# Filler matmuls on TensorE around the router and before the first chunk of the expert phases

A Trainium2 kernel in raw Bass, reviewed for correctness before it was run.

## The reference

~~~python
import numpy as np
import jax
import jax.numpy as jnp
def _softmax(x, axis=-1):
    return jax.nn.softmax(x, axis=axis)
def _gelu(x):
    return jax.nn.gelu(x, approximate=True)
def _silu(x):
    return jax.nn.silu(x)
def _sigmoid(x):
    return jax.nn.sigmoid(x)
def _layernorm(x, axis=-1, eps=1e-05):
    m = jnp.mean(x, axis=axis, keepdims=True)
    v = jnp.var(x, axis=axis, keepdims=True)
    return (x - m) / jnp.sqrt(v + eps)
def _scatter_add(tgt, idx, src, axis=0):
    return tgt.at[idx].add(src)
def _segment_sum(src, seg, n):
    return jax.ops.segment_sum(src, seg, n)
kernel_name = 'mk_xattn_ffn_d2_seqx_r4_fcbc5c'
def setup_inputs(seed: int=0):
    np.random.seed(seed)
    _w = jnp.asarray
    def _rec_inputs():
        import jax
        import jax.numpy as jnp
        _rk = jax.random.key(seed)
        x = 0.002226 + 0.9996 * jax.random.normal(jax.random.fold_in(_rk, 1), (4, 512, 256), jnp.float32)
        _lenS = 512 - jax.random.randint(jax.random.fold_in(_rk, 7), (4,), 0, max(1, 512 // 4) + 1, jnp.int32)
        _lenS2 = 1601 - jax.random.randint(jax.random.fold_in(_rk, 8), (4,), 0, max(1, 1601 // 4) + 1, jnp.int32)
        _ctx_1024P = jax.random.normal(jax.random.fold_in(_rk, 11), (4, 16, 256), jnp.float32)
        _ctx_1024c = jax.random.dirichlet(jax.random.fold_in(_rk, 511), 0.3 * jnp.ones((16,), jnp.float32), (4, 1601))
        _ctx_1024t = jnp.einsum('bsk,bkd->bsd', _ctx_1024c, _ctx_1024P)
        _ctx_1024t = _ctx_1024t * jax.lax.rsqrt(jnp.mean(jnp.square(_ctx_1024t)) + 1e-12) * 0.953939
        ctx_1024 = -0.000125008 + 0.999885 * (_ctx_1024t + 0.3 * jax.random.normal(jax.random.fold_in(_rk, 611), (4, 1601, 256), jnp.float32))
        return (x, ctx_1024)
    x, ctx_1024 = _rec_inputs()
    def _L0_xattn_setup():
        import jax, jax.numpy as jnp
        import numpy as np
        B, M, N, DIM, DH, H = (8, 1024, 64, 256, 128, 8)
        INNER = DH * H
        EPS = 1e-05
        def _layernorm(x, g, b):
            mu = jnp.mean(x, axis=-1, keepdims=True)
            var = jnp.var(x, axis=-1, keepdims=True)
            return (x - mu) * jax.lax.rsqrt(var + EPS) * g + b
        key = jax.random.key(seed)
        ks = jax.random.split(key, 8)
        sd = 0.02
        return {'x': jax.random.normal(ks[0], (B, M, DIM), jnp.float32), 'latents': jax.random.normal(ks[1], (B, N, DIM), jnp.float32), 'gamma_media': jnp.ones((DIM,), jnp.float32), 'beta_media': jnp.zeros((DIM,), jnp.float32), 'gamma_lat': jnp.ones((DIM,), jnp.float32), 'beta_lat': jnp.zeros((DIM,), jnp.float32), 'Wq': jax.random.normal(ks[2], (DIM, INNER), jnp.float32) * sd, 'bq': jnp.zeros((INNER,), jnp.float32), 'Wkv': jax.random.normal(ks[3], (DIM, 2 * INNER), jnp.float32) * sd, 'bkv': jnp.zeros((2 * INNER,), jnp.float32), 'Wo': jax.random.normal(ks[4], (INNER, DIM), jnp.float32) * sd, 'bo': jnp.zeros((DIM,), jnp.float32)}
    _L0_xattn_all = _L0_xattn_setup()
    _L0_xattn_in = {k: v for k, v in _L0_xattn_all.items() if k in ('gamma_media', 'beta_media', 'gamma_lat', 'beta_lat', 'Wq', 'bq', 'Wkv', 'bkv', 'Wo', 'bo')}
    del _L0_xattn_all
    def _L0_ffn_setup():
        import jax, jax.numpy as jnp
        import numpy as np
        TOP_K = 2
        CAPACITY_FACTOR = 1.0
        key = jax.random.key(seed)
        ks = jax.random.split(key, 4)
        sl, bs, hs, ffn, E = (512, 8, 256, 1024, 8)
        x = jax.random.normal(ks[0], (sl, bs, hs), dtype=jnp.float32)
        w_router = jax.random.normal(ks[1], (hs, E), dtype=jnp.float32) * 0.02
        w1 = jax.random.normal(ks[2], (E, hs, ffn), dtype=jnp.float32) * 0.02
        w2 = jax.random.normal(ks[3], (E, ffn, hs), dtype=jnp.float32) * 0.02
        bias = jnp.zeros((1, 1, hs), dtype=jnp.float32)
        return {'x': x, 'w_router': w_router, 'w1': w1, 'w2': w2, 'bias': bias}
    _L0_ffn_all = _L0_ffn_setup()
    _L0_ffn_in = {k: v for k, v in _L0_ffn_all.items() if k in ('w_router', 'w1', 'w2', 'bias')}
    del _L0_ffn_all
    def _L1_xattn_setup():
        import jax, jax.numpy as jnp
        import numpy as np
        NUM_HEADS = 8
        def _split_heads(x, h):
            b, n, c = x.shape
            return x.reshape(b, n, h, c // h).transpose(0, 2, 1, 3)
        key = jax.random.key(seed)
        ks = jax.random.split(key, 5)
        B, N, K, C = (16, 1024, 64, 256)
        return {'img_fea': jax.random.normal(ks[0], (B, N, C), dtype=jnp.float32), 'aud_fea': jax.random.normal(ks[1], (B, K, C), dtype=jnp.float32), 'Wq': jax.random.normal(ks[2], (C, C), dtype=jnp.float32) * 0.02, 'Wk': jax.random.normal(ks[3], (C, C), dtype=jnp.float32) * 0.02, 'Wv': jax.random.normal(ks[4], (C, C), dtype=jnp.float32) * 0.02, 'aq': 1, 'sigmoid': 0, 'softmax': 1}
    _L1_xattn_all = _L1_xattn_setup()
    _L1_xattn_in = {k: v for k, v in _L1_xattn_all.items() if k in ('Wq', 'Wk', 'Wv')}
    del _L1_xattn_all
    def _L1_ffn_setup():
        import jax, jax.numpy as jnp
        import numpy as np
        from jax import lax
        D = 256
        H = 1024
        E = 8
        TOPK = 2
        key = jax.random.key(seed)
        ks = jax.random.split(key, 7)
        s = 0.02
        return {'x': jax.random.normal(ks[0], (2, 512, D), dtype=jnp.float32), 'W1': jax.random.normal(ks[1], (E, D, H), dtype=jnp.float32) * s, 'b1': jnp.zeros((E, H), dtype=jnp.float32), 'W2': jax.random.normal(ks[2], (E, H, D), dtype=jnp.float32) * s, 'b2': jnp.zeros((E, D), dtype=jnp.float32), 'Wr': jax.random.normal(ks[3], (D, E), dtype=jnp.float32) * s, 'br': jnp.zeros((E,), dtype=jnp.float32)}
    _L1_ffn_all = _L1_ffn_setup()
    _L1_ffn_in = {k: v for k, v in _L1_ffn_all.items() if k in ('W1', 'b1', 'W2', 'b2', 'Wr', 'br')}
    del _L1_ffn_all
    return {'x': x, 'ctx_1024': ctx_1024, 'L0_xattn_gamma_media': _L0_xattn_in['gamma_media'], 'L0_xattn_beta_media': _L0_xattn_in['beta_media'], 'L0_xattn_gamma_lat': _L0_xattn_in['gamma_lat'], 'L0_xattn_beta_lat': _L0_xattn_in['beta_lat'], 'L0_xattn_Wq': _L0_xattn_in['Wq'], 'L0_xattn_bq': _L0_xattn_in['bq'], 'L0_xattn_Wkv': _L0_xattn_in['Wkv'], 'L0_xattn_bkv': _L0_xattn_in['bkv'], 'L0_xattn_Wo': _L0_xattn_in['Wo'], 'L0_xattn_bo': _L0_xattn_in['bo'], 'L0_ffn_w_router': _L0_ffn_in['w_router'], 'L0_ffn_w1': _L0_ffn_in['w1'], 'L0_ffn_w2': _L0_ffn_in['w2'], 'L0_ffn_bias': _L0_ffn_in['bias'], 'L1_xattn_Wq': _L1_xattn_in['Wq'], 'L1_xattn_Wk': _L1_xattn_in['Wk'], 'L1_xattn_Wv': _L1_xattn_in['Wv'], 'L1_ffn_W1': _L1_ffn_in['W1'], 'L1_ffn_b1': _L1_ffn_in['b1'], 'L1_ffn_W2': _L1_ffn_in['W2'], 'L1_ffn_b2': _L1_ffn_in['b2'], 'L1_ffn_Wr': _L1_ffn_in['Wr'], 'L1_ffn_br': _L1_ffn_in['br']}
def reference(x, ctx_1024, L0_xattn_gamma_media, L0_xattn_beta_media, L0_xattn_gamma_lat, L0_xattn_beta_lat, L0_xattn_Wq, L0_xattn_bq, L0_xattn_Wkv, L0_xattn_bkv, L0_xattn_Wo, L0_xattn_bo, L0_ffn_w_router, L0_ffn_w1, L0_ffn_w2, L0_ffn_bias, L1_xattn_Wq, L1_xattn_Wk, L1_xattn_Wv, L1_ffn_W1, L1_ffn_b1, L1_ffn_W2, L1_ffn_b2, L1_ffn_Wr, L1_ffn_br):
    import jax
    import jax.numpy as jnp
    def _L0_xattn_ref(x, latents, gamma_media, beta_media, gamma_lat, beta_lat, Wq, bq, Wkv, bkv, Wo, bo):
        import jax, jax.numpy as jnp
        import numpy as np
        B, M, N, DIM, DH, H = (8, 1024, 64, 256, 128, 8)
        INNER = DH * H
        EPS = 1e-05
        def _layernorm(x, g, b):
            mu = jnp.mean(x, axis=-1, keepdims=True)
            var = jnp.var(x, axis=-1, keepdims=True)
            return (x - mu) * jax.lax.rsqrt(var + EPS) * g + b
        b = x.shape[0]
        xn = _layernorm(x, gamma_media, beta_media)
        ln = _layernorm(latents, gamma_lat, beta_lat)
        q = ln @ Wq + bq
        kv_input = jnp.concatenate([xn, ln], axis=1)
        kv = kv_input @ Wkv + bkv
        k, v = jnp.split(kv, 2, axis=-1)
        def to_heads(t):
            return t.reshape(b, t.shape[1], H, DH).transpose(0, 2, 1, 3)
        q, k, v = (to_heads(q), to_heads(k), to_heads(v))
        q = q * DH ** (-0.5)
        sim = jnp.einsum('bhid,bhjd->bhij', q, k)
        attn = jax.nn.softmax(sim, axis=-1)
        out = jnp.einsum('bhij,bhjd->bhid', attn, v)
        out = out.transpose(0, 2, 1, 3).reshape(b, -1, INNER)
        return out @ Wo + bo
    def _L0_ffn_ref(x, w_router, w1, w2, bias):
        import jax, jax.numpy as jnp
        import numpy as np
        TOP_K = 2
        CAPACITY_FACTOR = 1.0
        sl, bs, hs = x.shape
        E = w_router.shape[1]
        xf = x.reshape(-1, hs)
        T = xf.shape[0]
        capacity = int(CAPACITY_FACTOR * TOP_K * T / E)
        scores = jax.nn.softmax(xf @ w_router, axis=-1)
        expert_weights, top_experts = jax.lax.top_k(scores, TOP_K)
        flat_e = top_experts.reshape(-1)
        flat_w = expert_weights.reshape(-1)
        N = flat_e.shape[0]
        order = jnp.argsort(flat_e, stable=True)
        bin_ids = flat_e[order]
        tpe = jnp.zeros((E,), jnp.int32).at[flat_e].add(1)
        starts = jnp.cumsum(tpe) - tpe
        offsets = jnp.arange(N) - starts[bin_ids]
        valid = offsets < capacity
        slot = jnp.where(valid, bin_ids * capacity + offsets, E * capacity)
        src = order // TOP_K
        xb = jnp.zeros((E * capacity + 1, hs), x.dtype).at[slot].set(xf[src])
        xb = xb[:-1].reshape(E, capacity, hs)
        h = jax.nn.gelu(jnp.einsum('ech,ehf->ecf', xb, w1))
        y = jnp.einsum('ecf,efh->ech', h, w2).reshape(E * capacity, hs)
        yv = jnp.where(valid[:, None], y[jnp.minimum(slot, E * capacity - 1)], 0.0)
        out = jnp.zeros((T, hs), x.dtype).at[src].add(flat_w[order][:, None] * yv)
        return out.reshape(sl, bs, hs) + bias
    def _L1_xattn_ref(img_fea, aud_fea, Wq, Wk, Wv, aq, sigmoid, softmax):
        import jax, jax.numpy as jnp
        import numpy as np
        NUM_HEADS = 8
        def _split_heads(x, h):
            b, n, c = x.shape
            return x.reshape(b, n, h, c // h).transpose(0, 2, 1, 3)
        if aq:
            query, key, value = (aud_fea, img_fea, img_fea)
        else:
            query, key, value = (img_fea, aud_fea, aud_fea)
        B, Nq, C = query.shape
        h = NUM_HEADS
        scale = (C // h) ** (-0.5)
        q = _split_heads(query @ Wq.T, h)
        k = _split_heads(key @ Wk.T, h)
        v = _split_heads(value @ Wv.T, h)
        attn = jnp.einsum('bhnd,bhmd->bhnm', q, k) * scale
        if sigmoid:
            attn = jax.nn.sigmoid(attn)
        if softmax:
            attn = jax.nn.softmax(attn, axis=-1)
        x = jnp.einsum('bhnm,bhmd->bhnd', attn, v)
        return x.transpose(0, 2, 1, 3).reshape(B, Nq, C)
    def _L1_ffn_ref(x, W1, b1, W2, b2, Wr, br):
        import jax, jax.numpy as jnp
        import numpy as np
        from jax import lax
        D = 256
        H = 1024
        E = 8
        TOPK = 2
        B, S, _ = x.shape
        xf = x.reshape(-1, D)
        logits = xf @ Wr + br
        topv, _ = lax.top_k(logits, TOPK)
        thresh = topv[:, TOPK - 1:TOPK]
        masked = jnp.where(logits >= thresh, logits, -jnp.inf)
        weights = jax.nn.softmax(masked, axis=-1)
        h = jax.nn.gelu(jnp.einsum('td,edh->eth', xf, W1) + b1[:, None, :], approximate=False)
        expert_out = jnp.einsum('eth,ehd->etd', h, W2) + b2[:, None, :]
        out = jnp.einsum('etd,te->td', expert_out, weights)
        return out.reshape(B, S, D)
    x = x + _L0_xattn_ref(ctx_1024, _layernorm(x, axis=-1), L0_xattn_gamma_media, L0_xattn_beta_media, L0_xattn_gamma_lat, L0_xattn_beta_lat, L0_xattn_Wq, L0_xattn_bq, L0_xattn_Wkv, L0_xattn_bkv, L0_xattn_Wo, L0_xattn_bo)
    x = x + _L0_ffn_ref(_layernorm(x, axis=-1), L0_ffn_w_router, L0_ffn_w1, L0_ffn_w2, L0_ffn_bias)
    x = x + _L1_xattn_ref(ctx_1024, _layernorm(x, axis=-1), L1_xattn_Wq, L1_xattn_Wk, L1_xattn_Wv, 1, 0, 1)
    x = x + _L1_ffn_ref(_layernorm(x, axis=-1), L1_ffn_W1, L1_ffn_b1, L1_ffn_W2, L1_ffn_b2, L1_ffn_Wr, L1_ffn_br)
    return x
_drawn_inputs = setup_inputs
def setup_inputs(seed=0):
    import zlib
    import numpy as np
    out = dict(_drawn_inputs(seed))
    spreads = {'L0_xattn_gamma_media': (1.0, 0.6),
     'L0_xattn_beta_media': (0.0, 0.452),
     'L0_xattn_gamma_lat': (1.0, 0.6),
     'L0_xattn_beta_lat': (0.0, 0.8),
     'L0_xattn_bq': (0.0, 0.8),
     'L0_xattn_bkv': (0.0, 0.1),
     'L0_xattn_bo': (0.0, 0.1),
     'L0_ffn_bias': (0.0, 0.1),
     'L1_ffn_b1': (0.0, 0.32),
     'L1_ffn_b2': (0.0, 0.1),
     'L1_ffn_br': (0.0, 0.1)}
    factors = {'L0_xattn_Wq': 8.0, 'L1_xattn_Wq': 6.436, 'L1_xattn_Wk': 6.583}
    for name, (base, spread) in spreads.items():
        noise = np.random.default_rng([zlib.crc32(name.encode()), seed]).standard_normal(out[name].shape)
        drawn = base * np.exp(spread * noise) if base else spread * noise
        out[name] = jnp.asarray(drawn.astype(out[name].dtype))
    for name, factor in factors.items():
        out[name] = (out[name] * factor).astype(out[name].dtype)
    return out
~~~

## The kernel before

This version passed the check below.

Parts that the change does not touch are left out, as marked.

~~~python
import itertools
from contextlib import ExitStack
import concourse.bass as bass
from concourse import mybir
F32 = mybir.dt.float32
F16 = mybir.dt.float16
BF16 = mybir.dt.bfloat16
ALU = mybir.AluOpType
ACT = mybir.ActivationFunctionType
AX = mybir.AxisListType
P = 128
B, S, D = 4, 512, 256
M = 1601
KC = D // P
NT = B * S // P
ST = S // P
MT = -(-M // P)
MR = M - (MT - 1) * P
WS = 16.0
EPS = 1e-5
H0, DH0 = 8, 128
J0 = S + M
JT0 = -(-J0 // P)
JR0 = J0 - (JT0 - 1) * P
INNER = H0 * DH0
# ... lines 26 to 47 left out
def attention0(nc, X, identf, io, xst, s_xst):
    KCH = chunks(J0)
    NK = len(KCH)
    NH = B * H0
    SCALE = DH0 ** -0.5 / (WS * WS)
    UNITS = [(j, j + 1) for j in range(0, JT0 - 1, 2)] + [(JT0 - 1,)]
    U = len(UNITS)
    LAG, RF, RP = 2, 3, 4
    NB = 3
    NOPEN = NB + 4
    TOP = U - 2
    SUM_AT = 2
    ON_POOL = {(4, 1), (5, 1), (6, 1)}
# ... lines 61 to 111 left out
    OPEN = opening()
    AT = [head_items(n) for n in range(NH)]
    CLOSE = [("S", NH - 1), ("O", NH - 1, 0), ("O", NH - 1, 1)]
    ALL = OPEN + [w for at in AT for unit in at for place in unit for w in place] + CLOSE
    IDX = {w: i for i, w in enumerate(ALL)}
    BANK = [i % NOPEN if i < len(OPEN) - 2 * NB else i % NB for i in range(len(ALL))]
    LAST = [max((j for j in range(max(0, i - 2 * NOPEN), i) if BANK[j] == BANK[i]), default=None) for i in range(len(ALL))]
    N_ACT = {"Q": 1, "K": 1, "V": 1, "T": 2, "O": 2, "M": 0, "L": 0, "S": 0, "B": 0, "R": 1}
    N_DVE = {"Q": 1, "K": 1, "V": 1, "T": 0, "O": 0, "M": 1, "L": 1, "S": 1, "B": 1, "R": 0}
    AH = list(itertools.accumulate(N_ACT[w[0]] for w in ALL))
    FR = list(itertools.accumulate(N_DVE[w[0]] for w in ALL))
    TORD = {w: i for i, w in enumerate(w for w in ALL if w[0] == "T")}
# ... lines 124 to 131 left out
    PER_POOL = len(ON_POOL)
    PER_DVE = JT0 - PER_POOL
# ... lines 134 to 146 left out
    SIZE = {"xs": ST, "xa": ST, "cs": MT, "ca": MT, "ln": ST, "ls": ST, "la": ST, "cn": MT, "sn": ST}
    CS1, CS2, CN1 = 4, 9, 4
    ORDER = [[("xs", 0), ("xa", 0), ("ln", 0), ("ls", 0), ("la", 0), ("cs", 0, CS1), ("sn", 0), ("cs", CS1, CS2),
              ("cs", CS2, MT), ("ca", 0), ("cn", 0, CN1), ("cn", CN1, MT)]]
    ORDER += [[(k, 0) for k in ("xs", "xa", "cs", "ca", "ln", "ls", "la", "cn", "sn")]] * (B - 1)
    NORMED = {}
# ... lines 153 to 159 left out
    RSTD = {(0, "x"): 1, (0, "l"): 2, (0, "c"): 3}
    for b in range(1, B):
        RSTD[b, "x"], RSTD[b, "c"], RSTD[b, "l"] = 3 * b + 1, 3 * b + 2, 3 * b + 3
    NORM_AT = {(0, 0): [("xs", 0, 4)], (0, 1): [("xa", 0, 4)],
# ... lines 164 to 168 left out
    RSTD_AT = {(1, 0): "x", (3, 0): "c", (3, 4): "l"}
    BIAS_AT = {(6, 1): 0, (6, 5): 1, (7, 1): 2, (7, 5): 3}
    STATS_AT = {(4, 4): 0, (4, 5): 1, (4, 6): 2, (4, 7): 3}
    Y_ADDED = {}
# ... lines 173 to 181 left out
    with ExitStack() as ctx:
        def sb(name, shape, dt):
            return ctx.enter_context(nc.sbuf_tensor("a_" + name, shape, dt))
        def pb(name, shape, dt=F32):
            return ctx.enter_context(nc.psum_tensor("a_" + name, shape, dt))
        used = []
        def sem(name):
            used.append(ctx.enter_context(nc.semaphore("a_" + name)))
# ... lines 190 to 844 left out
def experts(nc, X, identf, io, layer, yd, out, pool_sems, small, cleared, load_early=None, early_stats=None):
    E, F = 8, 1024
    FT = F // P
    T = B * S
    CH = 256
    IT = CH // P
    CAP = 2 * T // E
    NC = E * CAP // CH if layer == 0 else 2 * T // CH + E - 1
    PAIRS = (NC - 1) // 2
    HI = NC * IT
    ROW = D + E
    MAXC = T // CH
    TC = T // CH
    NTIE = E * TC
    FAR = 8192.0
# ... lines 860 to 862 left out
    GELU = ACT.Gelu_apprx_tanh if layer == 0 else ACT.Gelu
    NQ = NT // 4
    GI = KC * NQ
    PR = ring(FT, 4)
    HR = ring(FT, 3)
    PIECES = FT
    PH = PIECES // 2
    PS = KC * F // PH
    NLO = 4
    NB2 = 4
    NSMALL = 4 if layer else 2
    if layer:
        yd = out.rearrange("b s c -> (b s) c")
    with ExitStack() as ctx:
        tag = f"f{layer}_"
        def sb(name, shape, dt=F32):
            return ctx.enter_context(nc.sbuf_tensor(tag + name, shape, dt))
        def sem(name):
            return ctx.enter_context(nc.semaphore(tag + name))
# ... lines 882 to 898 left out
        LATE = 0 if early_stats is None else NT - ST
# ... lines 900 to 922 left out
        b1e = sb("b1e", [P, 2, FT])
        ones, upper = sb("ones", [P, P], F16), sb("upper", [P, P], F16)
        onef, warm = sb("onef", [P, 1]), sb("warm", [P, 1])
        revi = sb("revi", [P, E])
        lg, sh, ex, sc, sc2, eq, cand, wgt, wst = (
            sb(n, [P, NT, E]) for n in ("lg", "sh", "ex", "sc", "sc2", "eq", "cand", "wgt", "wst"))
        tot, tie = cand, sh
        sel = sb("sel", [P, NT + 1, E], F16)
        oh, at = sb("oh", [P, 2, NT, E]), sb("at", [P, 2, NT, E])
        if layer:
            m1, m2, f1, sm = (small[:, NT * i:NT * i + NT] for i in range(4))
        else:
            m1, m2, f1, sm = (sb(n, [P, NT]) for n in ("m1", "m2", "f1", "sm"))
        rs = sb("rs", [P, NT])
        pos, posi = sb("pos", [P, 2, NT]), sb("posi", [P, 2, NT], I32)
        lo, hi16 = sb("lo", [P, 2, NT]), sb("hi16", [P, 2, NT], F16)
        iloi, ihii, tidi, dmpi = sb("iloi", [P, P], I32), sb("ihii", [P, HI], I32), sb("tidi", [P, NT], I32), sb("dmpi", [P, IT], I32)
        ilo, ihi, tid, dmp = sb("ilo", [P, P], F16), sb("ihi", [P, HI], F16), sb("tid", [P, NT]), sb("dmp", [P, IT])
        void = sb("void", [P, NC, IT])
        gidx, sidx = sb("gidx", [P, HI], U32), sb("sidx", [P, HI], U32)
        table = sb("table", [1, NC], I32)
        xrow = nc.dram_tensor(tag + "xrow", (T + layer * CH, D), F32, kind="Internal").ap()
        wrow = nc.dram_tensor(tag + "wrow", (T + layer * CH, E), F32, kind="Internal").ap()
        psH = [ctx.enter_context(nc.psum_tensor(tag + f"psH{i}", [P, 512], F32)) for i in range(3)]
        psX = ctx.enter_context(nc.psum_tensor(tag + "psX", [P, 512], F32))
        psY = [ctx.enter_context(nc.psum_tensor(tag + f"psY{i}", [P, 512], F32)) for i in range(2 * IT)]
        ring4 = psH + [psX]
        psR = psY[2][:, 0:(NT + 1) * E].rearrange("p (t e) -> p t e", e=E)
        psI = psY[0][:, 0:HI]
        psC = psY[3][:, 0:E]
        s_const = sem("const")
        s_small = sem("small")
        s_w = [sem("w0"), sem("w1")]
        s_wh = sem("wh")
        s_wl = sem("wl")
        s_st = sem("st")
        s_mv = sem("mv")
        s_pool = sem("pool")
        s_rstd = sem("rstd")
        s_nt = sem("nt")
        s_tP = sem("tP")
        s_tH = sem("tH")
        s_tL = sem("tL")
        s_wr = sem("wr")
        s_cs = sem("cs")
        s_shift = sem("shift")
        s_lg = sem("lg")
        s_sh = sem("sh")
        s_ex = sem("ex")
        s_sel = sem("sel")
        s_rk = sem("rk")
        s_wst = sem("wst")
        s_hi = sem("hi")
        s_lo = sem("lo")
        s_id = sem("id")
        s_gidx = sem("gidx")
        s_sidx = sem("sidx")
        s_xst = sem("xst")
        s_wd = sem("wd")
        s_base = sem("base")
        s_done = sem("done")
        if layer:
            s_b1 = sem("b1")
            s_wgt = sem("wgt")
            s_tab = sem("tab")
            s_rest = sem("rest")
            s_wtP = sem("wtP")
            s_wtF = sem("wtF")
            s_wbP = sem("wbP")
            s_wbF = sem("wbF")
            s_fin = sem("fin")
            s_tied = sem("tied")
        class Loop:
            def __init__(self, name, per, xb):
                self.per = per
                self.xb = xb
                self.xP = sem(name + "xP")
                self.xH = sem(name + "xH")
                self.xL = sem(name + "xL")
                self.b1 = sem(name + "b1") if layer else None
                self.hP = sem(name + "hP")
                self.hH = sem(name + "hH")
                self.hF = sem(name + "hF")
                self.hL = sem(name + "hL")
                self.hU = sem(name + "hU")
                self.yF = sem(name + "yF")
        s_xb, s_ys, s_bst, s_xw = pool_sems
        main = Loop("m", 16 * IT, s_xb)
        loops = [main]
        if layer:
            ties = Loop("t", 16, [sem("txb0"), sem("txb1")])
            loops.append(ties)
        s_gate = sem("gate")
        s_yS = sem("yS")
        block = ctx.enter_context(nc.Block(no_gpsimd_drain=True))
        def pe_turn(pe, L, m, p):
            n = m * 2 + p
            pe.wait_ge(L.xb[p], m * L.per + L.per)
            pe.wait_ge(L.xL, n + 1)
            for k in range(KC):
                for u in range(IT):
                    ins = pe.transpose(psX[:, k * CH + u * P:k * CH + (u + 1) * P],
                                       xb[:, p, u, k * P:(k + 1) * P], identf[:, :])
            ins.then_inc(L.xP, 1)
        def hidden_slot(L, n, f):
            return (n * FT + f) % len(psH) if L is main else HR[f]
        def pe_hidden(pe, L, n, p, e, f):
            if L is main:
                if n * FT + f >= len(psH):
                    pe.wait_ge(L.hF, done(FT, n, f - len(psH)))
            else:
                dn, pf = before(HR, f)
                pe.wait_ge(L.hF, done(FT, n + dn, pf))
            ps = psH[hidden_slot(L, n, f)][:, 0:CH]
            for k in range(KC):
                ks = slice(k * F + f * P, k * F + (f + 1) * P)
                a, b_ = (w16[:, bass.ds(e, 1), part, ks].rearrange("p a f -> p (a f)") for part in (0, 1))
                pe.matmul(ps, a, xh[:, p, k, :], start=(k == 0), stop=False)
                pe.matmul(ps, a, xl[:, p, k, :], start=False, stop=False)
                ins = pe.matmul(ps, b_, xh[:, p, k, :], start=False, stop=(k == KC - 1))
            ins.then_inc(L.hP, 1)
        def pe_output(pe, L, n, p, e, f):
            ds = slice(f * D, (f + 1) * D)
            a, b_ = (w16[:, bass.ds(e, 1), part, ds].rearrange("p a d -> p (a d)") for part in (2, 3))
            if f == 0:
                pe.wait_ge(L.yF, n + 1)
            pe.wait_ge(L.hH, done(FT, n, f))
            for it in range(IT):
                y, h = psY[p * IT + it][:, 0:D], hh[:, PR[f], it * P:(it + 1) * P]
                pe.matmul(y, h, a, start=(f == 0), stop=False)
                pe.matmul(y, h, b_, start=False, stop=False)
            pe.wait_ge(L.hL, done(FT, n, f))
            for it in range(IT):
                y, h = psY[p * IT + it][:, 0:D], hl[:, PR[f], it * P:(it + 1) * P]
                ins = pe.matmul(y, h, a, start=False, stop=(f == FT - 1))
            ins.then_inc(L.hU, 1)
        def expert_of(pe, n):
            return pe.value_load(table[0:1, n:n + 1], min_val=0, max_val=E - 1)
        def pe_chunk(pe, L, m, p, experts_of, c, splits, last=False, e=None):
            n = m * 2 + p
            if experts_of is None:
                e, e_next = (min((n + i) * E // NC, E - 1) for i in range(2))
            elif L is not main:
                e, e_next = (pe.value_load(experts_of[0:1, bass.ds(c + (0 if last else i), 1)], min_val=0, max_val=E - 1)
                             for i in range(2))
            for f in range(2, FT):
                pe_hidden(pe, L, n, p, e, f)
                if f == 2 and splits and not layer and p == 0:
                    pe.wait_ge(s_wl, (m + 2) * PIECES)
                pe_output(pe, L, n, p, e, f - 2)
                if f == 3 and not last:
                    pe_turn(pe, L, m + p, 1 - p)
                if f == 4 and experts_of is not None and L is main:
                    e_next = e if last else expert_of(pe, n + 1)
            if not last:
                pe.wait_ge(L.xL, n + 3)
            if splits and layer:
                pe.wait_ge(s_wl, (n + 3) * PIECES)
            elif splits and p == 1:
                pe.wait_ge(s_wl, (m + 2) * PIECES + PH)
            for f in range(2):
                if not last:
                    pe_hidden(pe, L, n + 1, 1 - p, e_next, f)
                pe_output(pe, L, n, p, e, FT - 2 + f)
            return e_next
        def split_high(act, e, q):
            half, cs = q // PH, slice(q % PH * PS, (q % PH + 1) * PS)
            act.wait_ge(s_w[half], e * 16 + 16)
            act.nop(nofuse=True)
            w = w16[:, bass.ds(e, 1), 2 * half, cs].rearrange("p a f -> p (a f)")
            act.activation(w, stage[:, half, cs], ACT.Copy, scale=WS).then_inc(s_wh, 1)
        def split_low(v, e, q):
            half, cs = q // PH, slice(q % PH * PS, (q % PH + 1) * PS)
            v.wait_ge(s_wh, e * PIECES + q + 1)
            w = [w16[:, bass.ds(e, 1), 2 * half + part, cs].rearrange("p a f -> p (a f)") for part in (0, 1)]
            v.scalar_tensor_tensor(w[1], stage[:, half, cs], WS, w[0], ALU.mult, ALU.subtract).then_inc(s_wl, 1)
        def split_at(m, p, f):
            if layer:
                return [(m * 2 + p + 2, f)]
            return [(m + 1, p * PH + f // 2)] if f % 2 == 0 else []
        def act_turn(act, L, m, p):
            act.wait_ge(L.xP, m * 2 + p + 3)
            act.activation(xh[:, p, :, :].rearrange("p k t -> p (k t)"), psX[:, :], ACT.Copy).then_inc(L.xH, 1)
        def act_chunk(act, L, m, p, splits, last=False):
            n = m * 2 + p
            if layer:
                act.wait_ge(L.b1, n + 1)
# ... lines 1110 to 1152 left out
        LOOPS = ((0, (E - 2) // 2, True), ((E - 2) // 2, PAIRS, False)) if layer else ((0, PAIRS, True),)
        TAIL = range(2 * PAIRS, NC)
# ... lines 1155 to 1217 left out
        def _(g):
# ... lines 1219 to 1222 left out
            const(g.memset(mhalf[:, :], -0.5))
            const(g.memset(ones[:, :], 1.0))
            const(g.memset(onef[:, :], 1.0))
            const(g.memset(upper[:, :], 0.0))
            const(g.memset(sel[:, NT, :], 0.0))
            for e in range(E):
# ... lines 1229 to 1240 left out
            g.wait_ge(s_const, k[0])
            const(g.affine_select(out=upper[:, :], in_=upper[:, :], compare_op=ALU.is_ge, fill=1.0, base=0,
                                  pattern=[[-1, P]], channel_multiplier=1))
            const(g.iota(iloi[:, :], pattern=[[1, P]], base=0, channel_multiplier=0))
# ... lines 1245 to 1313 left out
                act.sem_inc(L.hF, FT)
                act.sem_inc(L.hH, FT)
            def normalize(q):
                act.wait_ge(s_shift, q + 1)
                act.nop(nofuse=True)
                for t in range(q * NT // 2, (q + 1) * NT // 2):
                    act.activation(xn[:, t, :], X[:, t, :], ACT.Identity, bias=shift[:, t:t + 1],
                                   scale=rstd[:, t:t + 1]).then_inc(s_nt, 1)
            act.wait_ge(s_small, 16 * NSMALL)
            act.activation(wrh[:, :, :], wr[:, :, :], ACT.Copy, scale=WS).then_inc(s_wr, 1)
            for i in range(GI):
                kk, q = i % KC, i // KC
                act.wait_ge(s_tP, i + 1)
                act.activation(xth[:, kk, q * 512:q * 512 + 512], ring4[i % 4][:, :], ACT.Copy).then_inc(s_tH, 1)
            def exponentials():
                act.wait_ge(s_sh, 1)
                act.activation(ex[:, :, :], sh[:, :, :], ACT.Exp).then_inc(s_ex, 1)
            normalize(0)
            if not layer:
                exponentials()
            normalize(1)
            for q in range(PH):
                split_high(act, 0, q)
            if layer:
                exponentials()
            for q in range(PH, PIECES):
                split_high(act, 0, q)
            if layer:
                for q in range(NQ):
                    act.wait_ge(s_wtP, q + 1)
                    act.activation(wt[:, 4 * q:4 * q + 4, :].rearrange("e t p -> e (t p)"), psH[q % 2][0:E, :],
                                   ACT.Copy).then_inc(s_wtF, 1)
                for i in range(NT // 2):
                    act.wait_ge(s_wbP, i + 1)
                    act.activation(wb[:, 2 * i:2 * i + 2, :].rearrange("p t c -> p (t c)"), psH[i % 3][:, :],
                                   ACT.Copy).then_inc(s_wbF, 1)
                    if i == NB2 - 1:
                        for q in range(PH):
                            split_high(act, 1, q)
            act.wait_ge(s_const, 3)
            act.activation(warm[:, :], onef[:, :], GELU)
            act_turn(act, main, 0, 0)
            if layer:
                for q in range(PH, PIECES):
                    split_high(act, 1, q)
            for first_m, last_m, splits in LOOPS:
                for m in range(first_m, last_m):
                    for p in range(2):
                        act_chunk(act, main, m, p, splits)
            for n in TAIL:
                act_chunk(act, main, n // 2, n % 2, False, last=n == NC - 1)
            if layer:
                act.wait_ge(s_tab, 2)
                found = act.value_load(flag[0:1, 0:1], min_val=0, max_val=T * E)
                with act.If(found > 0):
                    act.wait_ge(s_done, 1)
                    act_turn(act, ties, 0, 0)
                    with act.Fori(0, NTIE // 2) as m:
                        for p in range(2):
                            act_chunk(act, ties, m, p, False)
        @block.tensor
        def _(pe):
            for L in loops:
                pe.sem_inc(L.xP, 2)
                pe.sem_inc(L.hU, FT)
            for i in range(GI):
                kk, q = i % KC, i // KC
                if i >= 4:
                    pe.wait_ge(s_tL, i - 3)
                for u in range(4):
                    ins = pe.transpose(ring4[i % 4][:, u * P:(u + 1) * P], X[:, 4 * q + u, kk * P:(kk + 1) * P],
                                       identf[:, :])
                ins.then_inc(s_tP, 1)
            if layer:
                pe.wait_ge(s_small, 16 * NSMALL)
                pe.transpose(psY[1][:, 0:E * FT], b1r[:, :], identf[0:E * FT, 0:E * FT]).then_inc(s_b1, 1)
            pe.wait_ge(s_wr, 2)
            pe.wait_ge(s_const, 1)
            for kk in range(KC):
                for j, w in enumerate((wrh, wrl)):
                    ins = pe.matmul(psC, ones[:, :], w[:, kk, :], start=(kk == 0 and j == 0), stop=(kk == KC - 1 and j == 1))
            ins.then_inc(s_cs, 1)
            for t in range(NT):
                ts = slice(t * P, (t + 1) * P)
                if t % 4 == 0:
                    pe.wait_ge(s_tL, KC * (t // 4) + KC)
                for kk in range(KC):
                    for j, (a, w) in enumerate(((xth, wrh), (xth, wrl), (xtl, wrh))):
                        ins = pe.matmul(psY[0][:, t * E:(t + 1) * E], a[:, kk, ts], w[:, kk, :],
                                        start=(kk == 0 and j == 0), stop=(kk == KC - 1 and j == 2))
            ins.then_inc(s_lg, 1)
            pe.wait_ge(s_sel, 1)
            NR = NT + layer
            flat = sel[:, 0:NR, :].rearrange("p t e -> p (t e)")
            if not layer:
                pe.matmul(psR[:, 0:NR, :], ones[0:1, :], first[:, :, :], start=True, stop=False)
            pe.matmul(psR[:, 0:NR, :].rearrange("p t e -> p (t e)"), upper[:, :], flat, start=bool(layer), stop=False)
            for t in range(1, NR):
                ins = pe.matmul(psR[:, t:NR, :], ones[:, :],
                                sel[:, t - 1, :].unsqueeze(1).broadcast_to([P, NR - t, E]), start=False,
                                stop=(t == NR - 1))
            ins.then_inc(s_rk, 1)
            def pe_weighted_bias(i):
                if i >= 3:
                    pe.wait_ge(s_wbF, i - 2)
                for u in range(2):
                    ins = pe.matmul(psH[i % 3][:, u * D:(u + 1) * D], wt[:, 2 * i + u, :], b2[:, :], start=True, stop=True)
                ins.then_inc(s_wbP, 1)
            if layer:
                pe.wait_ge(s_wgt, 1)
                for q in range(NQ):
                    if q >= 2:
                        pe.wait_ge(s_wtF, q - 1)
                    for u in range(4):
                        ins = pe.transpose(psH[q % 2][0:E, u * P:(u + 1) * P], wgt[:, 4 * q + u, :], identf[:, :])
                    ins.then_inc(s_wtP, 1)
                pe.wait_ge(s_wtF, NQ)
                for i in range(NB2):
                    pe_weighted_bias(i)
            for i in range(2 * NT):
                q, t = i // NT, i % NT
                if layer and i == 2 * NT - 2 * NT // NLO:
                    pe_weighted_bias(NB2)
                pe.wait_ge(s_hi, q + 1)
                pe.wait_ge(s_lo, i // (2 * NT // NLO) + 1)
                ins = pe.matmul(psI, olo[:, q, t, :], ohi[:, q, t, :], start=(i == 0), stop=(i == 2 * NT - 1))
            ins.then_inc(s_id, 1)
            if layer:
                for i in range(NB2 + 1, NT // 2):
                    pe_weighted_bias(i)
                pe.wait_ge(s_wbF, NT // 2)
            pe_turn(pe, main, 0, 0)
            pe.wait_ge(main.xL, 2)
            pe.wait_ge(s_wl, PIECES + PH)
            for f in range(2):
                pe_hidden(pe, main, 0, 0, 0, f)
            if layer:
                pe.wait_ge(s_tab, 1)
                pe.wait_ge(s_wl, 2 * PIECES)
            e = expert_of(pe, 0) if layer else None
            for first_m, last_m, splits in LOOPS:
                for m in range(first_m, last_m):
                    for p in range(2):
                        e = pe_chunk(pe, main, m, p, table if layer else None, m * 2 + p, splits, e=e)
                if splits:
                    pe.wait_ge(s_wl, (E + 1) * PIECES)
            for n in TAIL:
                e = pe_chunk(pe, main, n // 2, n % 2, table if layer else None, n, False, last=n == NC - 1, e=e)
            if layer:
                pe.wait_ge(s_rest, 1)
                pe.wait_ge(main.yF, NC + 2)
                pe.matmul(psY[0][0:1, 0:1], onef[:, :], rest[:, :], start=True, stop=True).then_inc(s_rk, 1)
                pe.wait_ge(s_tab, 2)
                found = pe.value_load(flag[0:1, 0:1], min_val=0, max_val=T * E)
                with pe.If(found > 0):
                    pe.wait_ge(s_done, 1)
                    pe_turn(pe, ties, 0, 0)
                    pe.wait_ge(ties.xL, 2)
                    for f in range(2):
                        pe_hidden(pe, ties, 0, 0, 0, f)
                    with pe.Fori(0, NTIE // 2) as m:
                        for p in range(2):
                            pe_chunk(pe, ties, m, p, tie_e, m * 2 + p, False)
        @block.vector
        def _(v):
            v.sem_inc(s_wl, PIECES)
            for L in loops:
                v.sem_inc(L.xL, 1)
                v.sem_inc(L.hL, FT)
                v.sem_inc(L.yF, 2)
            v.sem_inc(s_yS, 2)
            ch = Chain(v, s_st)
            def op(ins):
                ch.step(ins)
                ch.wait()
            def stats(ts):
                for t in ts:
                    ch.step(v.bn_stats(stats_of(t), X[:, t, :]))
            def means(q):
                ch.wait()
                for t in range(q * NT // 2, (q + 1) * NT // 2):
                    ch.step(v.bn_aggr(mv[:, t, :], stats_of(t)))
                ch.wait()
                v.sem_inc(s_mv, 1)
            def shifts(q):
                ts = slice(q * NT // 2, (q + 1) * NT // 2)
                v.wait_ge(s_rstd, q + 1)
                op(v.scalar_tensor_tensor(shift[:, ts], mv[:, ts, 0], -1.0, rstd[:, ts], ALU.mult, ALU.mult))
                v.sem_inc(s_shift, 1)
            def turned_low(i):
                kk, q = i % KC, i // KC
                cs = slice(q * 512, q * 512 + 512)
                v.wait_ge(s_tH, i + 1)
                v.tensor_tensor(xtl[:, kk, cs], ring4[i % 4][:, :], xth[:, kk, cs], ALU.subtract).then_inc(s_tL, 1)
            def split_router():
                v.wait_ge(s_wr, 1)
                v.scalar_tensor_tensor(wrl[:, :, :], wr[:, :, :], WS, wrh[:, :, :], ALU.mult,
                                       ALU.subtract).then_inc(s_wr, 1)
            if early_stats is None:
                stats(range(0, NT // 2))
                means(0)
                turned_low(0)
                turned_low(1)
                split_router()
                stats(range(NT // 2, 3 * NT // 4))
                shifts(0)
                turned_low(2)
                turned_low(3)
                stats(range(3 * NT // 4, NT))
                means(1)
                for i in range(4, GI):
                    turned_low(i)
            else:
                v.wait_ge(s_early_st, LATE)
                stats(range(LATE, NT))
                means(0)
                turned_low(0)
                means(1)
                turned_low(1)
                split_router()
                shifts(0)
                for i in range(2, GI):
                    turned_low(i)
            shifts(1)
# ... lines 1538 to 1541 left out
            if layer:
                v.wait_ge(s_b1, 1)
                ch.step(v.tensor_copy(b1[:, :, :].rearrange("p e f -> p (e f)"), psY[1][:, 0:E * FT]))
                ch.step(v.tensor_copy(cf[:, :], ci[:, :]))
            def wide(t):
# ... lines 1547 to 1549 left out
            def first_of(src, mval, onehot):
# ... lines 1551 to 1553 left out
                op(v.tensor_tensor(onehot, along(revi), wide(f1), ALU.is_equal))
            products = psY[0][:, 0:NT * E].rearrange("p (t e) -> p t e", e=E)
            v.wait_ge(s_cs, 1)
            op(v.tensor_tensor(sc2[:, :, :], psC.unsqueeze(1).broadcast_to([P, NT, E]),
# ... lines 1558 to 1639 left out
            def take_rows(m, p):
                def take(n):
                    v.wait_ge(s_gate, n + 1)
                    v.wait_ge(s_yS, n + 1)
                    for it in range(IT):
                        ins = v.tensor_scalar(yb[:, p, it, :], psY[p * IT + it][:, 0:D], gate[:, p, it:it + 1], None, ALU.mult)
                    ins.then_inc(main.yF, 1)
                return take
# ... lines 1648 to 1674 left out
            if layer:
                v.wait_ge(s_rk, 2)
                op(v.tensor_copy(flag[:, :], psY[0][0:1, 0:1]))
                v.sem_inc(s_tab, 1)
                def take_ties(e, c, p):
                    def take(n):
                        v.wait_ge(ties.yF, n + 2)
                        for it in range(IT):
                            t = (c * 2 + p) * IT + it
                            xs = X[:, bass.ds(t, 1), :].rearrange("p a c -> p (a c)")
                            w = tie[:, bass.ds(t, 1), :].rearrange("p a e -> p (a e)")[:, bass.ds(e, 1)]
                            ins = v.scalar_tensor_tensor(xs, psY[p * IT + it][:, 0:D], w, xs, ALU.mult, ALU.add)
                        ins.then_inc(ties.yF, 1)
                    return take
# ... lines 1689 to 1705 left out
def attention1(nc, X, identf, io, xd, early, small, s_ys):
    H, DH = 8, 32
    G = H * DH // P
    HG = H // G
    JT, JR = MT, MR
    KCH = chunks(M)
    NK = len(KCH)
    NH = B * H
    SCALE = DH ** -0.5
    KR = 3 * DH + 1
    RESULTS = 2 * B * S // P // 2
    VC = 2 * DH + 1
    UNITS = [(j, j + 1) for j in range(0, JT - 1, 2)] + [(JT - 1,)]
    U = len(UNITS)
    NB = 3
    LAG, LATE, RF, RP = 4, 1, 4, 7
    ON_DVE = {(4, 1), (5, 1)}
    TOP = U - 1
    WHOLE = U - 1
    STACK = 6 * 16
# ... lines 1726 to 1742 left out
    MAXIMA = [(it, c) for c in range(NK - 1) for it in range(ST)]
    AHEAD = 3
    M_AT = [(5, 0), (5, 2), (6, 0), (0, 0), (0, 2), (0, 3), (1, 0), (1, 2), (2, 0), (2, 2), (2, 3), (3, 0)]
    PREP_AT = [(h, u, p) for h in range(6) for u, p in ((1, 1), (4, 1), (5, 1), (6, 1))]
    PREP_AT = [(h, u, p) for h, u, p in PREP_AT if (h, u) >= (0, LAG + 1)]
# ... lines 1748 to 1780 left out
    OPEN = opening()
    FIRST = [("M", 0, it, c) for it, c in MAXIMA] + [("L", 0), ("X", 0)]
    AT = [head_items(n) for n in range(NH)]
    ALL = OPEN + FIRST + [w for at in AT for unit in at for place in unit for w in place]
    IDX = {w: i for i, w in enumerate(ALL)}
    N_ACT = {"W": 1, "T": 1, "K": 1, "V": 1, "N": 1, "Q": 1, "M": 0, "L": 0, "X": 0}
    AH = list(itertools.accumulate(N_ACT[w[0]] - (w[0] == "V" and w[2] == WHOLE) for w in ALL))
# ... lines 1788 to 1798 left out
    PER_DVE = len(ON_DVE)
    PER_POOL = JT - 1 - PER_DVE
# ... lines 1801 to 1806 left out
    NORMED = {"xs": ST, "xa": 2 * ST, "nx": 3 * ST}
    NORM_AT = {(2, 0): ("xs", 0, ST), (2, 2): ("xa", 0, ST)}
    NORM_AT.update({(3, 1 + i): ("nx", i, i + 1) for i in range(ST)})
    RSTD_AT = (2, 5)
    NORM_FIRST = {6: "xs", 7: "xa", 9: "nx"}
    with ExitStack() as ctx:
        def sb(name, shape, dt=F32):
            return ctx.enter_context(nc.sbuf_tensor("c_" + name, shape, dt))
        def pb(name, shape):
            return ctx.enter_context(nc.psum_tensor("c_" + name, shape, F32))
        def sem(name):
            return ctx.enter_context(nc.semaphore("c_" + name))
# ... lines 1819 to 1842 left out
        mx = spare[:, P // 2:P // 2 + 2 * ST * NK].rearrange("p (a t c) -> p a t c", a=2, t=ST)
        ones = pl[0:2 * H, :, :, :].rearrange("p a b s -> p (a b s)")[:, 0:M]
        oned = nc.dram_tensor("c_oned", (2 * H * M,), F16, kind="Internal").ap()
        psA = [pb(f"psA{i}", [P, 512]) for i in range(NB)]
# ... lines 1847 to 1870 left out
        NCONST = 5
        @block.sync
        def _(sp):
# ... lines 1874 to 1897 left out
            for b in range(B):
                for c in range(1 if b == 0 else 2, NK):
                    load_context(b, c)
                    if (b, c) == (0, 2):
                        sp.wait_ge(s_const, 2)
                        sp.dma_start(oned.rearrange("(r m) -> r m", m=M), ones).then_inc(s_one, 16)
                        for one in s_ys:
                            sp.wait_ge(one, 16 * RESULTS)
# ... lines 1906 to 1917 left out
        def _(g):
            def rstds(b):
# ... lines 1920 to 1922 left out
                g.tensor_tensor(rstd[:, :], ve[:, :], mhalf[:, :], ALU.pow).then_inc(s_rstd, 1)
            for i, (t, val) in enumerate(((mhalf[:, :], -0.5), (ones, 1.0),
                                          (vst[:, :, :, :, 2 * DH:VC], WS), (vf[:, :, :, DH:2 * DH], 0.0),
                                          (vf[:, :, :, 2 * DH:VC], WS))):
# ... lines 1927 to 2310 left out
def build(nc, io, out, phases):
    with ExitStack() as ctx:
        X = ctx.enter_context(nc.sbuf_tensor("X", [P, NT, D], F32))
        identf = ctx.enter_context(nc.sbuf_tensor("identf", [P, P], F32))
        s_id = ctx.enter_context(nc.semaphore("s_id"))
        s_early = ctx.enter_context(nc.semaphore("s_early"))
        pool_sems = [([ctx.enter_context(nc.semaphore(f"f{l}_xb{p}")) for p in range(2)],
                      [ctx.enter_context(nc.semaphore(f"f{l}_ys{p}")) for p in range(2)],
                      ctx.enter_context(nc.semaphore(f"f{l}_bst")),
                      [ctx.enter_context(nc.semaphore(f"f{l}_xw{p}")) for p in range(2)]) for l in range(2)]
        sums = [nc.dram_tensor(f"f{l}_sums", (B * S + 2 * P, D), F32, kind="Internal").ap() for l in range(2)]
# ... lines 2322 to 2329 left out
        small = ctx.enter_context(nc.sbuf_tensor("small", [P, (NT - ST) * 6], F32))
        early_stats = (small[:, :].rearrange("p (t s) -> p t s", s=6), ctx.enter_context(nc.semaphore("s_stats")))
        if "A" in phases:
            cleared = attention0(nc, X, identf, io, *early_stats)
        with ExitStack() as two:
            wf = two.enter_context(nc.sbuf_tensor("c_wf", [P, 3, KC, D], F32))
            first = two.enter_context(nc.sbuf_tensor("c_cx0", [P, 4, D], F32))
# ... lines 2337 to 2348 left out
PHASES = "ABCD"
_INS = ['x', 'ctx_1024', 'L0_xattn_gamma_media', 'L0_xattn_beta_media', 'L0_xattn_gamma_lat', 'L0_xattn_beta_lat',
# ... lines 2351 to 2353 left out
def kernel(**inputs):
# ... lines 2355 to 2359 left out
    for name in _INS:
        a = np.ascontiguousarray(inputs[name])
        arrays[f"in_{name}"] = a
        io[name] = nc.dram_tensor(f"in_{name}", a.shape, F32, kind="ExternalInput").ap()
    out = nc.dram_tensor("out_0", (B, S, D), F32, kind="ExternalOutput").ap()
# ... lines 2365 to 2368 left out
~~~

## The change

The expert phases leave TensorE idle while the router picks experts and while the first chunk is gathered and split, so its clock gate falls back to half rate before the dense matmuls start. A helper, `pe_spin`, issues throwaway 128x128x128 fp16 matmuls of constants already in SBUF into the unused upper half of `psY[3]`. It is called 40 times after the logits, 40 or 72 times before the first `pe_turn`, and 12 times after it. Nothing reads the results, and no semaphore changes.

~~~diff
--- before.py
+++ after.py
@@ -1014,8 +1014,11 @@
             loops.append(ties)
         s_gate = sem("gate")
         s_yS = sem("yS")
         block = ctx.enter_context(nc.Block(no_gpsimd_drain=True))
+        def pe_spin(pe, times):
+            for i in range(times):
+                pe.matmul(psY[3][:, 256 + i % 2 * P:256 + i % 2 * P + P], ones[:, :], upper[:, :], start=True, stop=True)
         def pe_turn(pe, L, m, p):
             n = m * 2 + p
             pe.wait_ge(L.xb[p], m * L.per + L.per)
             pe.wait_ge(L.xL, n + 1)
@@ -1401,8 +1404,9 @@
                     for j, (a, w) in enumerate(((xth, wrh), (xth, wrl), (xtl, wrh))):
                         ins = pe.matmul(psY[0][:, t * E:(t + 1) * E], a[:, kk, ts], w[:, kk, :],
                                         start=(kk == 0 and j == 0), stop=(kk == KC - 1 and j == 2))
             ins.then_inc(s_lg, 1)
+            pe_spin(pe, 40)
             pe.wait_ge(s_sel, 1)
             NR = NT + layer
             flat = sel[:, 0:NR, :].rearrange("p t e -> p (t e)")
             if not layer:
@@ -1441,9 +1445,11 @@
             if layer:
                 for i in range(NB2 + 1, NT // 2):
                     pe_weighted_bias(i)
                 pe.wait_ge(s_wbF, NT // 2)
+            pe_spin(pe, 40 if layer else 72)
             pe_turn(pe, main, 0, 0)
+            pe_spin(pe, 12)
             pe.wait_ge(main.xL, 2)
             pe.wait_ge(s_wl, PIECES + PH)
             for f in range(2):
                 pe_hidden(pe, main, 0, 0, 0, f)
~~~

## The check

The check is the build for the chip, then a run in the instruction-level simulator with its race detector on. The run must end, and the outputs must be finite and agree with the reference within bounds. The ways it can end:

A. it passes
B. a data race: two accesses to the same memory (SBUF, PSUM or DRAM) that nothing orders, a PSUM bank conflict among them
C. a semaphore race: a wait that different increments can meet, or an increment or clear that is not ordered with a wait and can change what the wait sees
D. deadlock or hang: instructions wait on each other for ever, whether the build finds the cycle, the simulator stops, or the run times out
E. NaN or inf turns up in an output or on the way
F. wrong values: finite, but they differ from the reference by more than the check allows
G. a read of memory that was never written or still holds another tile's data, or an access out of bounds
H. the build refuses the kernel: no space, an operand or instruction that the hardware rules do not allow, or a check of the builder such as low-precision accumulation
I. the chip stops the program with an error

## The review, before the run

**psY[3], first spin (least trust).**
- `psC = psY[3][:, 0:E]` holds the router's column sums, 8 columns of that bank. `pe_spin` writes columns 256..511. The bytes are disjoint, but a [P, 512] fp32 tensor is exactly one 2 KiB bank, and both accesses cover all 128 partitions.
- VectorE reads `psC` after `v.wait_ge(s_cs, 1)`, in `v.tensor_tensor(sc2[:, :, :], psC.unsqueeze(1).broadcast_to(...)`.
- Before the first `pe_spin(pe, 40)`, TensorE has waited for `s_wr` 2, `s_const` 1 and, through the logits loop, `s_tL` up to KC*3+KC = 8.
- The eighth `s_tL` increment comes from `turned_low(GI - 1)`. In VectorE's program that precedes `shifts(1)`, and the `psC` read follows `shifts(1)`. So `s_tL` >= 8 says nothing about that read.
- `s_cs` runs from TensorE to VectorE and gives no back edge. The first back edge is `pe.wait_ge(s_sel, 1)`, which comes after the spin.
- So 40 matmul writes and one VectorE read of the same bank and quadrants are unordered. The Trainium skill's PSUM page says any two engines in one bank and quadrant collide even at disjoint columns, and that guarding must be by bank.
- Before the change, TensorE's next write to `psY[3]` was the output of chunk 1, well after `s_sel`.
- Timing may hide it. After the eighth `s_tL`, TensorE still has 4*2*3 = 24 small logits matmuls. VectorE has a [P, 8] shift, some unseen lines and, in layer 1, the `b1` and `cf` copies before it reads `psC`. The margin is short, and no wait enforces it.

**`upper` in the first spin.**
- GpSimd writes it twice: a memset, then `affine_select` after `g.wait_ge(s_const, k[0])`. It was previously first read after `s_sel`.
- Now it is read after only `s_const` >= 1, plus `s_rstd` >= 1 reached through `shifts(0)` and `turned_low(3)`. Whether the first rstd follows the `affine_select` in GpSimd's program lies in omitted lines. This is a second possible unordered pair.
- `ones` was already read by the column-sum matmul at this point, so it adds nothing new.

**Second and third spins.** Both follow `s_sel`, `s_hi` and `s_lo`, so VectorE has finished with `psC` and `upper` is complete. `psY[3]` is next written by TensorE itself for n=1, p=1, it=1, in program order. VectorE reads it later, for that chunk's output. Safe.

**Written-bits.** Each spin matmul has `start=True, stop=True`. It clears bits over the bank but not data, so `psC` keeps its values. The `psC` group is already closed. Chunk output begins with `start=(f == 0)`, so it does not accumulate onto spin results. `psI` is in `psY[0]`, `psR` in `psY[2]` and the `b1` transpose in `psY[1]`; none is touched.

**Semaphores and hang.** `pe_spin` has no wait and no increment. `s_lg` stays attached to the last logits matmul, and `ins` is reassigned before its next use. The `xL`, `wl` and `xP` counts are unchanged. The delay before `pe_turn` only postpones `xP`, and no engine needs to act on the spin for TensorE to proceed.

**Shapes and dtypes.** Both operands are [128, 128] F16. The output is 128 fp32 columns, 256..383 or 384..511, within the bank. K = M = 128, which is legal.

**Numerics.** Sums of 0/1 constants are finite and are never read. Routing and outputs would be unchanged if the reads are intact.

The likely failure is the unordered same-bank pair in `psY[3]`. A pass needs the detector to compare only bytes or actual overlap in time, and also needs `upper` to be ordered.

A 0.29, B 0.63, C 0.01, D 0.01, E 0.01, F 0.01, G 0.02, H 0.01, I 0.01

Forecast: B.

## The result

The version failed with a data race.

~~~text
PsumBankConflict: PSUM bank conflict (core 0): DVE READ(f0_psY3) and the earlier PE WRITE(f0_psY3) both use PSUM bank 7, partitions 0-31, and nothing orders them: the earlier instruction is PE instruction #7711 and engine DVE is only synchronized with PE instructions through #7608. Two engines may not access one 2048-byte PSUM bank within the same 32-partition quadrant at the same time, reads included and whether or not their bytes overlap (here partitions 0-127 on PE and 0-127 on DVE): the bank is one single-ported RAM per partition and the hardware does not arbitrate. On trn2 the NEFF runs to completion and NRT reports TRAINIUM_NC_ERROR_TYPE_PSUM_COLLISION (NRT_EXEC_COMPLETED_WITH_ERR, code 1004), a colliding read can return corrupted data and a colliding Activation or DVE write is mostly dropped; measured for every pairing of a PE write, an Activation read or write and a DVE read or write in one block, clean across quadrants and across banks. Order the two with a semaphore wait, or put them on different banks. (neuron-cc's scheduler fences such pairs, in a pass concourse does not run; Tile serializes the accesses to each PSUM bank.)
Prior Instruction I-22795 :  PE Matmult out=[dt.float32@f0_psY3_set+256:[[512, 128], [1, 128]]] in=[dt.float16@f0_upper_set:[[128, 128], [1, 128]], dt.float16@f0_ones_set:[[128, 128], [1, 128]]] start_tensor_calc=True stop_tensor_calc=True tile_size=(128, 128) tile_position=(0, 0) 
Current Instruction I-25156 : DVE TensorTensor wait:S[f0_cs]>=1 out=[dt.float32@f0_sc2_set:[[128, 128], [1, 128]]] in=[dt.float32@f0_psY3_set:[[512, 128], [0, 16], [1, 8]], dt.float32@f0_mv_set:[[32, 128], [2, 16], [0, 8]]] op=AluOpType.mult  update:S[f0_st]++1
~~~

## The repair

A later version passed the same check. Against the failing version:

~~~diff
--- before.py
+++ after.py
@@ -1009,21 +1009,21 @@
         s_xb, s_ys, s_bst, s_xw = pool_sems
         main = Loop("m", 16 * IT, s_xb)
         loops = [main]
         if layer:
             ties = Loop("t", 16, [sem("txb0"), sem("txb1")])
             loops.append(ties)
         s_gate = sem("gate")
         s_yS = sem("yS")
         block = ctx.enter_context(nc.Block(no_gpsimd_drain=True))
-        def pe_spin(pe, times):
+        def pe_spin(pe, bank, times):
             for i in range(times):
-                pe.matmul(psY[3][:, 256 + i % 2 * P:256 + i % 2 * P + P], ones[:, :], upper[:, :], start=True, stop=True)
+                pe.matmul(bank[:, i % 2 * P:i % 2 * P + P], ones[:, :], upper[:, :], start=True, stop=True)
         def pe_turn(pe, L, m, p):
             n = m * 2 + p
             pe.wait_ge(L.xb[p], m * L.per + L.per)
             pe.wait_ge(L.xL, n + 1)
             for k in range(KC):
                 for u in range(IT):
                     ins = pe.transpose(psX[:, k * CH + u * P:k * CH + (u + 1) * P],
                                        xb[:, p, u, k * P:(k + 1) * P], identf[:, :])
             ins.then_inc(L.xP, 1)
@@ -1399,19 +1399,19 @@
             for t in range(NT):
                 ts = slice(t * P, (t + 1) * P)
                 if t % 4 == 0:
                     pe.wait_ge(s_tL, KC * (t // 4) + KC)
                 for kk in range(KC):
                     for j, (a, w) in enumerate(((xth, wrh), (xth, wrl), (xtl, wrh))):
                         ins = pe.matmul(psY[0][:, t * E:(t + 1) * E], a[:, kk, ts], w[:, kk, :],
                                         start=(kk == 0 and j == 0), stop=(kk == KC - 1 and j == 2))
             ins.then_inc(s_lg, 1)
-            pe_spin(pe, 40)
+            pe_spin(pe, psX, 40)
             pe.wait_ge(s_sel, 1)
             NR = NT + layer
             flat = sel[:, 0:NR, :].rearrange("p t e -> p (t e)")
             if not layer:
                 pe.matmul(psR[:, 0:NR, :], ones[0:1, :], first[:, :, :], start=True, stop=False)
             pe.matmul(psR[:, 0:NR, :].rearrange("p t e -> p (t e)"), upper[:, :], flat, start=bool(layer), stop=False)
             for t in range(1, NR):
                 ins = pe.matmul(psR[:, t:NR, :], ones[:, :],
                                 sel[:, t - 1, :].unsqueeze(1).broadcast_to([P, NR - t, E]), start=False,
@@ -1440,21 +1440,21 @@
                     pe_weighted_bias(NB2)
                 pe.wait_ge(s_hi, q + 1)
                 pe.wait_ge(s_lo, i // (2 * NT // NLO) + 1)
                 ins = pe.matmul(psI, olo[:, q, t, :], ohi[:, q, t, :], start=(i == 0), stop=(i == 2 * NT - 1))
             ins.then_inc(s_id, 1)
             if layer:
                 for i in range(NB2 + 1, NT // 2):
                     pe_weighted_bias(i)
                 pe.wait_ge(s_wbF, NT // 2)
-            pe_spin(pe, 40 if layer else 72)
+            pe_spin(pe, psX, 40 if layer else 72)
             pe_turn(pe, main, 0, 0)
-            pe_spin(pe, 12)
+            pe_spin(pe, psY[3], 12)
             pe.wait_ge(main.xL, 2)
             pe.wait_ge(s_wl, PIECES + PH)
             for f in range(2):
                 pe_hidden(pe, main, 0, 0, 0, f)
             if layer:
                 pe.wait_ge(s_tab, 1)
                 pe.wait_ge(s_wl, 2 * PIECES)
             e = expert_of(pe, 0) if layer else None
             for first_m, last_m, splits in LOOPS:
~~~

## Why

**The fault.** `psC = psY[3][:, 0:E]` and the target of `pe_spin`, `psY[3][:, 256 + i % 2 * P:...]`, are different columns of one [P, 512] fp32 tensor. That tensor is exactly one 2048-byte bank, bank 7 in the message. Disjoint bytes do not help, because the rule goes by bank and 32-partition quadrant. Both accesses cover partitions 0-127.

**The order of events in layer 0.**
- TensorE closes the column sums and signals with `ins.then_inc(s_cs, 1)`.
- It then runs the logits: NT * KC * 3 = 16 * 2 * 3 = 96 matmuls. `pe_spin(pe, 40)` follows at once.
- VectorE finishes `turned_low` and `shifts(1)`, waits `v.wait_ge(s_cs, 1)`, and reads `psC` into `sc2`.

The wait on `s_cs` covers TensorE only up to the column sums. Nothing makes TensorE wait for VectorE's read before the spin. Its last wait on VectorE there is `s_tL` at KC * 3 + KC = 8, which comes from `turned_low(7)`, ahead of the read in VectorE's program. The next one, `pe.wait_ge(s_sel, 1)`, stands after the spin.

**The numbers in the message.** VectorE is synchronized through #7608 and the conflicting write is #7711, which is 103 later. That fits #7608 being the matmul that raises `s_cs`. The 96 logits matmuls fill most of the gap. Since 96 + 40 = 136 exceeds 103, the write lies in the first of the three `pe_spin` calls. Its offset `+256` means an even `i`. Which even `i` depends on whether waits have numbers of their own, and the evidence does not say.

**What the repair does.** `pe_spin` takes a bank, and the first call becomes `pe_spin(pe, psX, 40)`. This line removes the conflict. `psX` is `ring4[3]`, last used there by the transpose with i = 7. ScalarE's read of it raises `s_tH` to 8. VectorE's read follows that and raises `s_tL` to 8. TensorE has waited for that value before the last four logits tiles. So no reader of `psX` is left when the spin starts, and the next uses are TensorE's own second spin and `pe_turn`, in program order. This is a cure, since the two engines no longer share a bank there.

**The other lines.** The third call stays on `psY[3]`, because ScalarE reads `psX` once `pe_turn` has raised `L.xP`. It now writes columns 0..255, over `psC` itself, and the check passes, so by then the `psC` read is ordered. The column shift is not the cure. The second call also moves to `psX`. By code order it follows `pe.wait_ge(s_sel, 1)`, so `psY[3]` should have served there too, but that was not run.

**Not settled.** The message names only `f0_psY3`. Layer 1 runs the same lines and would have the same unordered pair, but no run shows it. Whether the read and the write overlap in time is not reported either. The passing version still reads `upper` at the first spin with no new wait, so no race on `upper` was found there.

## On a chip

It can do harm on a chip whenever the read and a spin matmul meet in time: the Trainium skill's PSUM page measured that a TensorE write against a VectorE read in one bank and quadrant ends with error 1004, and that colliding reads mostly return wrong data. Here the spoiled value would be the router's column sums, and through them possibly the choice of experts. Nothing shown tells how often the two would meet on silicon.

## The review in hindsight

The forecast was right, and the cause it named is the one reported. The deciding step was to look for a back edge from the `psC` read to TensorE: it counted `s_tL` up to 8, placed `turned_low(GI - 1)` before the read, and saw that "The first back edge is `pe.wait_ge(s_sel, 1)`, which comes after the spin."

The weak step is "Timing may hide it." The message complains that "nothing orders them" and reports no overlap in time, so a margin in time was weak ground for probability left on a pass. The estimate of that margin also left out a wait: it listed "a [P, 8] shift", but `shifts(1)` first executes `v.wait_ge(s_rstd, q + 1)`, which can hold VectorE while TensorE runs on into the spin.

The second suspicion, `upper`, did not come true: the repaired version reads it at the same place, without a new wait, and passes.

## What to carry to other kernels

Scratch space in PSUM must be chosen by bank and quadrant, not by free columns: list every reader and writer of the whole bank, on every engine. When filler work is put ahead of an existing wait, find, for each earlier access by another engine, the wait already passed by the filler's engine that orders that access before the filler; a semaphore from writer to reader orders nothing in the other direction. For the bank chosen, check too that nothing still needs its data, that no accumulation group is open in it, and that the next access by another engine waits, directly or through a chain of other engines' waits and increments, for an increment on the filler itself, or on a compute instruction or a drain that the filler's engine issues after the filler (a bare `nop` or `sem_inc` does not show the filler complete).
